# A change to a kernel

A Trainium2 kernel in Tile. Each change is traced through the code before it is run; then its result is given, and at the end why.

## The inputs

From the reference program:

~~~python
kernel_name = 'mk_adj_resnorm_d2_adj_512_b98d68'
def setup_inputs(seed: int = 0):
    np.random.seed(seed)
    _w = jnp.asarray
    def _rec_inputs():
        import jax
        import jax.numpy as jnp
        _gk = jax.random.key(seed)
        x = -0.0002928 + 1 * jax.random.normal(jax.random.fold_in(_gk, 1), (32, 512, 512), jnp.float32)
        _a = jax.random.bernoulli(jax.random.fold_in(_gk, 2), 0.0625, (512, 512))
        _a = jnp.logical_or(_a, jnp.swapaxes(_a, -1, -2))
        _a = jnp.logical_or(_a, jnp.eye(512, dtype=bool))
        _af = _a.astype(jnp.float32)
        adj = _af
        return x, adj
    x, adj = _rec_inputs()
    def _L0_gnn_setup():
        import jax, jax.numpy as jnp
        import numpy as np
        B, N, D = (4, 2048, 512)
        H, HD = (8, 64)
        key = jax.random.key(seed)
        ks = jax.random.split(key, 6)
        x = jax.random.normal(ks[0], (B, N, D), dtype=jnp.float32)
        adj = (jax.random.uniform(ks[1], (N, N)) < 0.1).astype(jnp.float32)
        adj = jnp.maximum(adj, jnp.eye(N, dtype=jnp.float32))
        s = 0.02
        Wq = jax.random.normal(ks[2], (D, H * HD), dtype=jnp.float32) * s
        Wk = jax.random.normal(ks[3], (D, H * HD), dtype=jnp.float32) * s
        Wv = jax.random.normal(ks[4], (D, H * HD), dtype=jnp.float32) * s
        bq = jnp.zeros((H * HD,), dtype=jnp.float32)
        bk = jnp.zeros((H * HD,), dtype=jnp.float32)
        bv = jnp.zeros((H * HD,), dtype=jnp.float32)
        return {'x': x, 'adj': adj, 'Wq': Wq, 'bq': bq, 'Wk': Wk, 'bk': bk, 'Wv': Wv, 'bv': bv}
    _L0_gnn_all = _L0_gnn_setup()
    _L0_gnn_in = {k: v for k, v in _L0_gnn_all.items() if k in ('Wq', 'bq', 'Wk', 'bk', 'Wv', 'bv', )}
    del _L0_gnn_all
    def _L1_gnn_setup():
        import jax, jax.numpy as jnp
        import numpy as np
        B, N, D, O = (8, 4096, 512, 512)
        key = jax.random.key(seed)
        k1, k2, k3, k4 = jax.random.split(key, 4)
        x = jax.random.normal(k1, (B, N, D), dtype=jnp.float32)
        adj = jax.random.uniform(k2, (N, N), dtype=jnp.float32)
        weight = jax.random.normal(k3, (D, O), dtype=jnp.float32) * 0.02
        bias = jax.random.normal(k4, (O,), dtype=jnp.float32) * 0.02
        return {'x': x, 'adj': adj, 'weight': weight, 'bias': bias}
    _L1_gnn_all = _L1_gnn_setup()
    _L1_gnn_in = {k: v for k, v in _L1_gnn_all.items() if k in ('weight', 'bias', )}
    del _L1_gnn_all
    return {
        "x": x,
        "adj": adj,
        "L0_gnn_Wq": _L0_gnn_in["Wq"],
        "L0_gnn_bq": _L0_gnn_in["bq"],
        "L0_gnn_Wk": _L0_gnn_in["Wk"],
        "L0_gnn_bk": _L0_gnn_in["bk"],
        "L0_gnn_Wv": _L0_gnn_in["Wv"],
        "L0_gnn_bv": _L0_gnn_in["bv"],
        "L1_gnn_weight": _L1_gnn_in["weight"],
        "L1_gnn_bias": _L1_gnn_in["bias"],
    }
~~~

## The kernel

This version passes the check below.

~~~python
from contextlib import ExitStack
import concourse.bass as bass
import concourse.tile as tile
from concourse import mybir
from concourse.masks import make_identity
from concourse._compat import with_exitstack
FP = mybir.dt.float32
FR = mybir.dt.float32r
I32 = mybir.dt.int32
U8 = mybir.dt.uint8
AF = mybir.ActivationFunctionType
ALU = mybir.AluOpType
AX = mybir.AxisListType
EPS = 1e-5
NEG = -1.0e9
P = 128
HD = 64
FACTORS = {1: ("A11", "B11"), 2: ("A12", "B21"), 3: ("S4", "B22"), 4: ("A22", "T4"),
           5: ("S1", "T1"), 6: ("S2", "T2"), 7: ("S3", "T3")}
ORDER = (1, 5, 6, 7, 2, 3, 4)
A_AT = {"A11": 0, "A12": 1, "A21": 2, "S3": 2, "A22": 3, "S1": 4, "S2": 5, "S4": 6}
B_AT = {"B11": 0, "B21": 1, "B12": 2, "T3": 2, "B22": 3, "T1": 4, "T2": 5, "T4": 6}
SQ = 32
XIN = 4
GROUP = 4
BOUND = 1.0e20
def load_row(nc, pool, v, name):
    t = pool.tile([P, v.shape[0]], FP, name=name)
    nc.sync.dma_start(t, bass.AP(tensor=v.tensor, offset=v.offset, ap=[[0, P], [1, v.shape[0]]]))
    return t
def load_col(nc, pool, v, name):
    t = pool.tile([P, v.shape[0] // P], FP, name=name)
    nc.sync.dma_start(t, v.rearrange("(c p) -> p c", p=P))
    return t
def load_weight(pool, w, name, queue):
    t = pool.tile([P, w.shape[0] // P, w.shape[1]], FP, name=name)
    queue.dma_start(t, w.rearrange("(c p) f -> p c f", p=P))
    return t
@with_exitstack
def general_kernel(ctx: ExitStack, tc, x, adj, Wq, bq, Wk, bk, Wv, bv, W1, b1, out):
    nc = tc.nc
    B, N, D = x.shape
    H = Wq.shape[1] // HD
    NB, DB = N // P, D // P
    root = float(HD) ** 0.5
    consts = ctx.enter_context(tc.tile_pool(name="g_consts", bufs=1))
    work = ctx.enter_context(tc.tile_pool(name="g_work", bufs=1))
    psum = ctx.enter_context(tc.tile_pool(name="g_psum", bufs=1, space=bass.MemoryType.PSUM))
    ident = consts.tile([P, P], FP, name="g_ident")
    make_identity(nc, ident)
    eps = consts.tile([P, 1], FP, name="g_eps")
    nc.gpsimd.memset(eps, EPS)
    wq = load_weight(consts, Wq, "g_wq", nc.scalar)
    wk = load_weight(consts, Wk, "g_wk", nc.sync)
    wv = load_weight(consts, Wv, "g_wv", nc.scalar)
    w1 = load_weight(consts, W1, "g_w1", nc.scalar)
    bq_c = load_col(nc, consts, bq, "g_bq")
    bk_c = load_col(nc, consts, bk, "g_bk")
    bv_r = load_row(nc, consts, bv, "g_bv")
    b1_r = load_row(nc, consts, b1, "g_b1")
    adj_s = consts.tile([P, NB, N], FP, name="g_adj")
    nc.sync.dma_start(adj_s, adj.rearrange("(c p) m -> p c m", p=P))
    mask = consts.tile([P, NB, N], FP, name="g_mask")
    nc.vector.tensor_scalar(mask, adj_s, 0.0, NEG * root, op0=ALU.is_equal, op1=ALU.mult)
    def transpose(dst, src):
        for c in range(NB):
            pt = psum.tile([P, NB, P], FP, name="g_pt")
            for m in range(NB):
                nc.tensor.transpose(pt[:, m, :], src[:, c, m * P:(m + 1) * P], ident)
            nc.vector.tensor_copy(dst[:, :, c * P:(c + 1) * P], pt)
    def product(dst, left, right, bias=None, col=None):
        for r in range(NB):
            pm = psum.tile([P, N], FP, name="g_pm")
            for d in range(DB):
                nc.tensor.matmul(pm, left[:, d, r * P:(r + 1) * P], right[:, d, :],
                                 start=(d == 0), stop=(d == DB - 1))
            if bias is not None:
                nc.vector.tensor_add(dst[:, r, :], pm, bias)
            elif col is not None:
                nc.vector.tensor_scalar(dst[:, r, :], pm, col[:, r:r + 1], None, op0=ALU.add)
            else:
                nc.vector.tensor_copy(dst[:, r, :], pm)
    def norm(rows):
        stat = work.tile([P, NB, 2], FP, name="g_stat")
        for c in range(NB):
            st = work.tile([P, nc.vector.BN_STATS_DIM], FP, name="g_bnst")
            nc.vector.bn_stats(st, rows[:, c, :])
            nc.vector.bn_aggr(stat[:, c, :], st)
        rstd = work.tile([P, NB], FP, name="g_rstd")
        nc.scalar.activation(rstd, stat[:, :, 1], AF.Sqrt, bias=eps)
        nc.vector.reciprocal(rstd, rstd)
        for c in range(NB):
            nc.vector.tensor_scalar(rows[:, c, :], rows[:, c, :], stat[:, c, 0:1], rstd[:, c:c + 1],
                                    op0=ALU.subtract, op1=ALU.mult)
    adjT = consts.tile([P, NB, N], FP, name="g_adjT")
    transpose(adjT, adj_s)
    with tc.For_i(0, B, 1) as b:
        rows = work.tile([P, NB, D], FP, name="g_x")
        nc.sync.dma_start(rows, x[bass.ds(b, 1)].rearrange("o (c p) d -> p (o c) d", p=P))
        flip = work.tile([P, NB, N], FP, name="g_flip")
        transpose(flip, rows)
        q = work.tile([P, NB, N], FP, name="g_q")
        k = work.tile([P, NB, N], FP, name="g_k")
        v = work.tile([P, NB, D], FP, name="g_v")
        product(q, wq, flip, col=bq_c)
        product(k, wk, flip, col=bk_c)
        product(v, flip, wv, bias=bv_r)
        for c in range(NB):
            for h in range(H):
                lanes, hp = slice((h % 2) * HD, (h % 2 + 1) * HD), h // 2
                ps = psum.tile([P, N], FP, name="g_ps")
                nc.tensor.matmul(ps, q[lanes, hp, c * P:(c + 1) * P], k[lanes, hp, :], start=True, stop=True)
                neg = work.tile([P, N], FP, name="g_neg")
                nmax = work.tile([P, 1], FP, name="g_nmax")
                total = work.tile([P, 1], FP, name="g_sum")
                nc.vector.tensor_tensor_reduce(neg, ps, mask[:, c, :], scale=-1.0 / root, scalar=3.0e38,
                                               op0=ALU.add, op1=ALU.min, accum_out=nmax)
                e = work.tile([P, 1, N], FP, name="g_e")
                nc.scalar.activation(e[:, 0, :], neg, AF.Exp, bias=nmax, scale=-1.0, accum_out=total)
                pt = psum.tile([P, NB, P], FP, name="g_pt")
                for j in range(NB):
                    nc.tensor.transpose(pt[:, j, :], e[:, 0, j * P:(j + 1) * P], ident)
                et = work.tile([P, NB, P], FP, name="g_et")
                nc.vector.tensor_copy(et, pt)
                po = psum.tile([P, HD], FP, name="g_po")
                for j in range(NB):
                    nc.tensor.matmul(po, et[:, j, :], v[:, j, h * HD:(h + 1) * HD],
                                     start=(j == 0), stop=(j == NB - 1))
                nc.vector.reciprocal(total, total)
                att = work.tile([P, HD], FP, name="g_att")
                nc.vector.tensor_scalar(att, po, total, None, op0=ALU.mult)
                row = rows[:, c, h * HD:(h + 1) * HD]
                nc.vector.tensor_add(row, row, att)
        norm(rows)
        y = work.tile([P, NB, N], FP, name="g_flip")
        product(y, rows, adjT)
        for c in range(NB):
            nc.vector.tensor_add(rows[:, c, :], rows[:, c, :], b1_r)
        z = work.tile([P, NB, D], FP, name="g_v")
        product(z, y, w1)
        nc.vector.tensor_add(rows, rows, z)
        norm(rows)
        nc.sync.dma_start(out[bass.ds(b, 1)].rearrange("o (c p) d -> p (o c) d", p=P), rows)
def gnn_resnorm_kernel(tc, *args):
    nc = tc.nc
    with tc.tile_pool(name="verdict", bufs=1) as keep:
        verdict = keep.tile([1, 1], I32, name="verdict")
        fast_kernel(tc, verdict, *args)
        amiss = nc.values_load(verdict[0:1, 0:1], min_val=0, max_val=1,
                               skip_runtime_bounds_check_because="it is a comparison's result, 0 or 1")
        with tc.If(amiss > 0):
            general_kernel(tc, *args)
@with_exitstack
def fast_kernel(ctx: ExitStack, tc, verdict, x, adj, Wq, bq, Wk, bk, Wv, bv, W1, b1, out):
    nc = tc.nc
    B, N, D = x.shape
    H = Wq.shape[1] // HD
    HP = H // 2
    NB = N // P
    DB = D // P
    assert N == 512 and D == 512 and H * HD == D
    root = float(HD) ** 0.5
    consts = ctx.enter_context(tc.tile_pool(name="consts", bufs=1))
    work = ctx.enter_context(tc.tile_pool(name="work", bufs=2))
    psum = ctx.enter_context(tc.tile_pool(name="psum", bufs=1, space=bass.MemoryType.PSUM))
    ctx.enter_context(tc.manual_schedule())
    def bank(*shape):
        return psum.tile([P, *shape], FP, name="bank", tag="bank", bufs=8)
    X, IN = {}, {}
    half = N // 2
    def load(b):
        X[b] = work.tile([P, NB, D], FP, name="xT" if b == B - 1 > 1 else "xs", bufs=1 if b == B - 1 > 1 else 2)
        nc.sync.dma_start(X[b], x[b].rearrange("(c p) d -> p c d", p=P))
    def load_blocks(b):
        for c in range(NB):
            IN[b, c] = work.tile([P, D], FP, name="xin", bufs=XIN)
            nc.sync.dma_start(IN[b, c], x[b, c * P:(c + 1) * P, :])
    def load_squares(b):
        for d in range(DB):
            IN[b, d] = work.tile([P, N // SQ, SQ], FP, name="xin", bufs=XIN)
            for i in range(P // SQ):
                cols = x[b, :, d * P + i * SQ:d * P + (i + 1) * SQ]
                nc.sync.dma_start(IN[b, d][i * SQ:(i + 1) * SQ, :, :], cols.rearrange("(j r) f -> r j f", r=SQ))
    def load_factors(w, name):
        t = consts.tile([P, 7, 2, half], FP, name=name)
        for s in range(2):
            nc.sync.dma_start(t[:, 2 * s:2 * s + 2, :, :].rearrange("p a c f -> p (a c) f"),
                              w[:, s * half:(s + 1) * half].rearrange("(c p) f -> p c f", p=P))
        return t
    load_blocks(0)
    wq = load_factors(Wq, "wq")
    bq_c = load_col(nc, consts, bq, "bq_c")
    wk = load_factors(Wk, "wk")
    bk_c = load_col(nc, consts, bk, "bk_c")
    adj_s = work.tile([P, NB, N], FP, name="yT", bufs=1)
    nc.sync.dma_start(adj_s, adj.rearrange("(c p) m -> p c m", p=P))
    wv = load_factors(Wv, "wv")
    bv_r = load_row(nc, consts, bv, "bv_r")
    if B > 1:
        load_squares(1)
    load(0)
    w1 = load_factors(W1, "w1")
    b1_r = load_row(nc, consts, b1, "b1_r")
    if B > 1:
        load(1)
    ident = consts.tile([P, P], FP, name="ident")
    make_identity(nc, ident)
    ones = consts.tile([P, 1], FP, name="ones")
    nc.gpsimd.memset(ones, 1.0)
    fold = consts.tile([P, SQ], FP, name="fold")
    nc.gpsimd.tensor_add(fold, ident[:, 0:SQ], ident[:, SQ:2 * SQ])
    for i in (2, 3):
        nc.gpsimd.tensor_add(fold, fold, ident[:, i * SQ:(i + 1) * SQ])
    eps = consts.tile([P, 1], FP, name="eps")
    nc.gpsimd.memset(eps, EPS)
    sums = consts.tile([P, NB, GROUP], FP, name="sums")
    inverses = consts.tile([P, NB, GROUP], FP, name="inverses")
    nc.gpsimd.memset(sums, 0.0)
    nc.gpsimd.memset(inverses, 0.0)
    adjT = consts.tile([P, NB, N], FR, name="adjT")
    inexact = consts.tile([P, NB], FP, name="inexact")
    gap = consts.tile([P, NB, N], U8, name="gap")
    def adjacency(c):
        pt = bank(NB, P)
        for m in range(NB):
            nc.tensor.transpose(pt[:, m, :], adj_s[:, c, m * P:(m + 1) * P], ident)
        nc.scalar.activation(adjT[:, :, c * P:(c + 1) * P], pt, AF.Copy)
        nc.vector.tensor_scalar(gap[:, :, c * P:(c + 1) * P], pt, 0.0, None, op0=ALU.is_equal)
    def look_for_low_half(c):
        kept = work.tile([P, N], FR, name="high")
        nc.scalar.activation(kept, adj_s[:, c, :], AF.Copy)
        cut = work.tile([P, N], FP, name="attT")
        nc.vector.tensor_tensor(cut, adj_s[:, c, :], kept.bitcast(FP), op=ALU.not_equal)
        nc.vector.tensor_reduce(inexact[:, c:c + 1], cut, axis=AX.X, op=ALU.add)
    XT, QT, KT, V = {}, {}, {}, {}
    def sum_weights(w, n):
        b11, b21, b12, b22, t1, t2, t4 = (w[:, i, :, :] for i in range(7))
        nc.vector.tensor_sub(*((t1, b12, b11), (b12, b22, b12), (t2, b22, t1), (t4, b21, t2))[n])
    def combine(w, bias):
        for n in range(4):
            sum_weights(w, n)
        width = bias.shape[1] // 2
        nc.vector.tensor_sub(bias[:, width:], bias[:, width:], bias[:, :width])
    def combine_rows(t):
        a11, a12, a21, _, s1, s2, s4 = (t[:, i, :, :] for i in range(7))
        nc.gpsimd.tensor_sub(s2, s1, a11)
        nc.gpsimd.tensor_sub(a21, a11, a21)
        nc.gpsimd.tensor_sub(s4, a12, s2)
    def x_transpose(b, c):
        if c == 0:
            XT[b] = work.tile([P, 7, 2, half], FP, name="xT", bufs=1)
        xt = XT[b]
        pt = bank(2, 2, P)
        for d in range(DB):
            nc.tensor.transpose(pt[:, d // 2, d % 2, :], IN[b, c][:, d * P:(d + 1) * P], ident)
        below, cols = c // 2, slice(c % 2 * P, (c % 2 + 1) * P)
        nc.scalar.activation(xt[:, 2 * below:2 * below + 2, :, cols], pt, AF.Copy)
        if below:
            nc.vector.tensor_add(xt[:, A_AT["S1"], :, cols], pt[:, 1, :, :], xt[:, A_AT["A21"], :, cols])
    def turn_squares(b, d):
        if d == 0:
            XT[b] = work.tile([P, 7, 2, half], FP, name="xT", bufs=1)
        xt = XT[b]
        nc.vector.transpose(xt[:, d // 2:d // 2 + 3:2, d % 2, :],
                            IN[b, d].rearrange("p j f -> p (j f)").rearrange("p (a n) -> p a n", a=2))
    def sum_rows(b):
        xt = XT[b]
        if b:
            nc.gpsimd.tensor_add(xt[:, A_AT["S1"], :, :], xt[:, A_AT["A21"], :, :], xt[:, A_AT["A22"], :, :])
        combine_rows(xt)
    def block_product(pm, t, w, i, turned=False):
        left, right = FACTORS[i]
        left, right = t[:, A_AT[left], :, :], w[:, B_AT[right], :, :]
        if turned:
            left, right = right, left
        for r in range(2):
            for d in range(2):
                nc.tensor.matmul(pm[:, r, :], left[:, d, r * P:(r + 1) * P], right[:, d, :],
                                 start=(d == 0), stop=(d == 1))
    def project(b, which, i):
        w, bias, store = {"q": (wq, bq_c, QT), "k": (wk, bk_c, KT), "v": (wv, bv_r, V)}[which]
        values = which == "v"
        if i == 1:
            store[b] = [work.tile([P, NB, half] if values else [P, 2, N], FP, name=which, bufs=3 if values else 2) for _ in range(2)]
        if values:
            c11, c12 = (t[:, 0:2, :] for t in store[b])
            c21, c22 = (t[:, 2:4, :] for t in store[b])
        else:
            c11, c12 = (t[:, :, 0:half] for t in store[b])
            c21, c22 = (t[:, :, half:] for t in store[b])
        pm = bank(2, half)
        block_product(pm, XT[b], w, i, turned=not values)
        add = nc.vector.tensor_add
        if i in (1, 5):
            out_, s = (c11, 0) if i == 1 else (c22, 1)
            if values:
                add(out_, pm, bias[:, None, s * half:(s + 1) * half].to_broadcast([P, 2, half]))
            else:
                for r in range(2):
                    nc.scalar.activation(out_[:, r, :], pm[:, r, :], AF.Identity,
                                         bias=bias[:, 2 * s + r:2 * s + r + 1])
        elif i == 6:
            add(c12, pm, c11)
        elif i == 7:
            add(c21, pm, c12)
            nc.gpsimd.tensor_add(c12, c12, c22)
            nc.gpsimd.tensor_add(c22, c22, c21)
        else:
            into = {2: c11, 3: c12, 4: c21}[i]
            add(into, pm, into)
    def flips(b):
        return [(turn_squares if b else x_transpose, b, c) for c in range(NB)] + [(sum_rows, b)] if b < B else []
    def projections(b):
        if b >= B:
            return []
        units = [(project, b, which, i) for which in "qkv" for i in ORDER]
        for n in (5, 12):
            units[n:n + 4] = units[n + 2:n + 4] + units[n:n + 2]
        return units
    STAT, RSTD, SHIFT, HIGH, LOW = {}, {}, {}, {}, {}
    def statistics(b, which, c):
        if b + which not in STAT:
            STAT[b + which] = work.tile([P, 2 * NB, 2], FP, name="stat", bufs=3)
            RSTD[b + which] = work.tile([P, 2 * NB], FP, name="rstd", bufs=3)
            SHIFT[b + which] = work.tile([P, 2 * NB], FP, name="shift", bufs=3)
        st = work.tile([P, nc.vector.BN_STATS_DIM], FP, name="bnst")
        nc.vector.bn_stats(st, X[b][:, c, :])
        nc.vector.bn_aggr(STAT[b + which][:, which * NB + c, :], st)
    def square_root(t, slots):
        nc.scalar.activation(RSTD[t][:, slots], STAT[t][:, slots, 1], AF.Sqrt, bias=eps)
    def invert_root(t, slots):
        rstd = RSTD[t][:, slots]
        nc.vector.reciprocal(rstd, rstd)
        nc.vector.scalar_tensor_tensor(SHIFT[t][:, slots], STAT[t][:, slots, 0], -1.0, rstd,
                                       op0=ALU.mult, op1=ALU.mult)
    def normalise(t, slot):
        row = X[t - slot // NB][:, slot % NB, :]
        nc.scalar.activation(row, row, AF.Identity, bias=SHIFT[t][:, slot:slot + 1],
                             scale=RSTD[t][:, slot:slot + 1])
    def split_high(b, d):
        if b == B - 2 and d > 1:
            both = work.tile([P, 2, NB, P], FR, name="k", bufs=2)
            high, low = both[:, 0, :, :], both[:, 1, :, :]
        else:
            high = work.tile([P, NB, P], FR, name="high")
            low = work.tile([P, NB, P], FR, name="low")
        HIGH[b, d], LOW[b, d] = high, low
        nc.scalar.activation(high, X[b][:, :, d * P:(d + 1) * P], AF.Copy)
    def split_low(b, d):
        cols = X[b][:, :, d * P:(d + 1) * P]
        nc.vector.tensor_sub(LOW[b, d], cols, HIGH[b, d].bitcast(FP))
        nc.gpsimd.tensor_add(cols, cols, b1_r[:, None, d * P:(d + 1) * P].to_broadcast([P, NB, P]))
    def split(b, d):
        split_high(b, d)
        split_low(b, d)
    def store(b, blocks=None):
        for c in blocks or ():
            nc.sync.dma_start(out[b, c * P:(c + 1) * P, :], X[b][:, c, :])
        if blocks is None:
            nc.sync.dma_start(out[b].rearrange("(c p) d -> p c d", p=P), X[b])
    def turn_over(b):
        store(b - 2)
        load(b)
    YT, MIX = {}, {}
    def aggregate(b, d):
        if d == 0:
            YT[b] = work.tile([P, 7, 2, half], FP, name="yT", bufs=1)
        yt = YT[b]
        pm = bank(2, half)
        parts = [part[:, m, :] for part in (LOW.pop((b, d)), HIGH.pop((b, d))) for m in range(NB)]
        for n, part in enumerate(parts):
            nc.tensor.matmul(pm.rearrange("p a n -> p (a n)"), part, adjT[:, n % NB, :],
                             start=(n == 0), stop=(n == 2 * NB - 1))
        nc.scalar.activation(yt[:, d // 2:d // 2 + 3:2, d % 2, :], pm, AF.Copy)
        if d >= 2:
            nc.vector.tensor_add(yt[:, A_AT["S1"], d % 2, :], pm[:, 1, :], yt[:, A_AT["A21"], d % 2, :])
        if d == DB - 1:
            combine_rows(yt)
    def split_rows(b, c):
        high = HIGH[b, c] = work.tile([P, D], FR, name="high")
        low = LOW[b, c] = work.tile([P, D], FR, name="low")
        row = X[b][:, c, :]
        nc.scalar.activation(high, row, AF.Copy)
        nc.vector.tensor_sub(low, row, high.bitcast(FP))
    def add_bias(b, c):
        nc.vector.tensor_add(X[b][:, c, :], X[b][:, c, :], b1_r)
    def aggregate_rows(b):
        yt = YT[b] = work.tile([P, 7, 2, half], FP, name="yT", bufs=1)
        banks = [bank(2, half) for _ in range(DB)]
        for c in range(NB):
            for d, pm in enumerate(banks):
                for part in (LOW[b, c], HIGH[b, c]):
                    nc.tensor.matmul(pm.rearrange("p a n -> p (a n)"), part[:, d * P:(d + 1) * P], adjT[:, c, :],
                                     start=(c == 0 and part is LOW[b, c]), stop=(c == NB - 1 and part is HIGH[b, c]))
        for d, pm in enumerate(banks):
            block = yt[:, d // 2:d // 2 + 3:2, d % 2, :]
            if d % 2:
                nc.vector.tensor_copy(block, pm)
            else:
                nc.scalar.activation(block, pm, AF.Copy)
            if d >= 2:
                nc.vector.tensor_add(yt[:, A_AT["S1"], d % 2, :], pm[:, 1, :], yt[:, A_AT["A21"], d % 2, :])
        combine_rows(yt)
    def convolve(b, i):
        pm = bank(2, half)
        block_product(pm, YT[b], w1, i)
        x11, x12, x21, x22 = (X[b][:, 2 * r:2 * r + 2, s * half:(s + 1) * half] for r in range(2) for s in range(2))
        if i == 1:
            MIX[b] = work.tile([P, 2, half], FP, name="mix", tag="q" if b >= B - 3 else "low", bufs=2)
            nc.scalar.activation(MIX[b], pm, AF.Copy)
        if i in (6, 7):
            nc.vector.tensor_add(MIX[b], pm, MIX[b])
            for block in (x12,) if i == 6 else (x22, x21):
                nc.gpsimd.tensor_add(block, block, MIX[b])
        for block in {1: (x11,), 5: (x12, x22), 2: (x11,), 3: (x12,), 4: (x21,)}.get(i, ()):
            nc.vector.tensor_add(block, pm, block)
    def aggregation(b):
        return [[(f, b, d) for d in range(DB)] if b >= 0 else [] for f in (split, aggregate)]
    def convolution(b):
        return [(convolve, b, i) for i in (1, 2, 5, 6, 7, 3, 4)] if b >= 0 else []
    E, ES, AT, PART, INVERSE = {}, {}, {}, {}, {}
    PAIRS = GROUP // 2
    def scores(b, g):
        later = []
        for hp in range(g * PAIRS, (g + 1) * PAIRS):
            for j in range(NB):
                e = E[b, hp, j] = work.tile([P, 2, N], FP, name="e", bufs=8)
                ps = [bank(N) for _ in range(2)]
                for s in range(2):
                    lanes = slice(s * HD, (s + 1) * HD)
                    keys, queries = KT[b][hp // 2][lanes, hp % 2, :], QT[b][hp // 2][lanes, hp % 2, :]
                    nc.tensor.matmul(ps[s], keys[:, j * P:(j + 1) * P], queries, start=True, stop=True)
                for s in range(2):
                    nc.vector.scalar_tensor_tensor(e[:, s, :], gap[:, j, :], NEG * root, ps[s],
                                                   op0=ALU.mult, op1=ALU.add)
                nc.scalar.activation(e, e, AF.Exp, scale=1.0 / root)
            added = [(add_exponentials, b, hp, j) for j in range(1, NB)]
            if hp % PAIRS:
                later = added
            else:
                run(added)
        return later
    def add_exponentials(b, hp, j):
        if j == 1:
            ES[b, hp] = work.tile([P, 2, N], FP, name="es", bufs=PAIRS)
        nc.gpsimd.tensor_add(ES[b, hp], ES[b, hp] if j > 1 else E[b, hp, 0], E[b, hp, j])
    def attend(b, hp):
        po = bank(N)
        for j in range(NB):
            e = E.pop((b, hp, j))
            for s in range(2):
                h = 2 * (hp % 2) + s
                values = V[b][hp // 2][:, j, h * HD:(h + 1) * HD]
                nc.tensor.matmul(po[s * HD:(s + 1) * HD, :], values, e[:, s, :],
                                 start=(j == 0), stop=(j == NB - 1))
        AT[b, hp] = work.tile([P, N], FP, name="attT")
        nc.scalar.activation(AT[b, hp], po, AF.Copy)
    def fold_squares(b, hp):
        if hp % PAIRS == 0:
            PART[b, hp // PAIRS] = work.tile([P, GROUP, N // SQ], FP, name="part")
        es = ES.pop((b, hp))
        for s in range(2):
            square = work.tile([P, N // SQ, SQ], FP, name="square", bufs=1)
            nc.vector.transpose(square.rearrange("p j f -> p (j f)"), es[:, s, :])
            nc.vector.tensor_reduce(PART[b, hp // PAIRS][:, 2 * (hp % PAIRS) + s, :], square, axis=AX.X, op=ALU.add)
    def add_up(b, g):
        part = PART.pop((b, g)).rearrange("p h (j i) -> p i j h", i=P // SQ)
        pm = bank(NB, GROUP)
        for i in range(P // SQ):
            nc.tensor.matmul(pm[i * SQ:(i + 1) * SQ, :, :], fold, part[:, i, :, :], start=True, stop=True,
                             tile_position=(0, i * SQ))
        inverse = INVERSE[b, g] = work.tile([P, NB, GROUP], FP, name="inverse")
        nc.vector.reciprocal(inverse, pm)
        nc.vector.tensor_add(sums, pm, sums)
        nc.gpsimd.tensor_add(inverses, inverses, inverse)
    def residual(b, hp):
        at = AT.pop((b, hp))
        pt = bank(NB, 2, HD)
        for c in range(NB):
            nc.tensor.transpose(pt[:, c, :, :], at[:, c * P:(c + 1) * P], ident)
        first = 2 * hp % GROUP
        inverse = INVERSE[b, 2 * hp // GROUP][:, :, first:first + 2]
        nc.vector.tensor_mul(pt, pt, inverse[:, :, :, None].to_broadcast([P, NB, 2, HD]))
        cols = X[b][:, :, hp * P:(hp + 1) * P]
        nc.vector.tensor_add(cols, pt.rearrange("p c s d -> p c (s d)"), cols)
        if hp == HP - 1 and b < B - 1:
            for c in range(NB):
                statistics(b, 0, c)
    def judge():
        seen = consts.tile([P, 3], FP, name="seen")
        nc.vector.tensor_reduce(seen[:, 0:1], sums, axis=AX.XY, op=ALU.add)
        nc.vector.tensor_reduce(seen[:, 1:2], inverses, axis=AX.XY, op=ALU.add)
        nc.vector.tensor_reduce(seen[:, 2:3], inexact, axis=AX.X, op=ALU.add)
        well = consts.tile([P, 3], FP, name="well")
        nc.vector.tensor_scalar(well[:, 0:2], seen[:, 0:2], BOUND, None, op0=ALU.is_le)
        nc.vector.tensor_scalar(well[:, 2:3], seen[:, 2:3], 0.0, None, op0=ALU.is_equal)
        nc.vector.tensor_mul(well[:, 0:1], well[:, 0:1], well[:, 1:2])
        nc.vector.tensor_mul(well[:, 0:1], well[:, 0:1], well[:, 2:3])
        return well[:, 0:1]
    def run(units):
        for unit in units:
            unit[0](*unit[1:])
    run(flips(0))
    combine(wq, bq_c)
    first = projections(0)
    run(first[:5])
    combine(wk, bk_c)
    run(first[5:9])
    combine(wv, bv_r)
    for c in range(NB):
        adjacency(c)
        run(first[9 + c:10 + c])
    run(first[13:16])
    later = scores(0, 0)
    run(first[16:18] + later + first[18:])
    def norm(t, which):
        if t - which < 0:
            return []
        lo, hi = which * NB, (which + 1) * NB
        return [(square_root, t, slice(lo, hi)), (invert_root, t, slice(lo, hi))] + [
            (normalise, t, slot) for slot in range(lo, hi)]
    def folds(b, g):
        return [(fold_squares, b, hp) for hp in range(g * PAIRS, (g + 1) * PAIRS)]
    def survey(b):
        return [(statistics, b, 1, c) for c in range(NB)] if b >= 0 else []
    def weighed(units):
        weight = {project: 0.5, aggregate: 0.55, x_transpose: 0.13, convolve: 0.5}
        return [(u, weight.get(u[0], 0.0)) for u in units]
    def units_of(b):
        made, turned = projections(b + 1), flips(b + 2)
        splits, gathered = aggregation(b - 1)
        young, old, seen = norm(b - 1, 0) if b < B - 1 else [], norm(b - 1, 1), survey(b - 2)
        ready = [(turn_over, b)] if 1 < b < B - 1 else []
        if b == B - 1:
            older = convolution(b - 2)
            lows = [(split_low, b - 1, d) for d in range(DB - 1)]
            units = weighed(lows[:2] + older[:3] + lows[2:] + splits[3:] + older[3:5] + folds(b, 1)[:1] + older[5:] + gathered[:2]
                            + folds(b, 1)[1:] + gathered[2:] + seen)
            return units, [sum(w for _, w in units)] * 2
        if old:
            both = [[(f, b - 1, slice(0, 2 * NB))] for f in (square_root, invert_root)]
            behind = [seen[:2], seen[2:]] + both + [old[2:4], old[4:] + ready] + [[u] for u in young[2:]]
        else:
            behind = [ready] + [[u] for u in young]
        if b == 0:
            behind = [[]] + [[(sum_weights, w1, n)] for n in range(4)] + [[(look_for_low_half, c)] for c in range(NB)]
        behind += [[] for _ in range(11 - len(behind))] + [splits[:1], [], splits[1:2]]
        behind += [[] for _ in range(16 - len(behind))]
        units = []
        for k, unit in enumerate(made[:16]):
            units += [unit] + behind[k]
        first = sum(w for _, w in weighed(units))
        values = made[16:]
        units += values[:3] + gathered[:1] + splits[2:3] + gathered[1:2] + values[3:] + splits[3:]
        if b == B - 2 > 0:
            units += [(load, B - 1)]
        units += gathered[2:3] + turned[:1] + gathered[3:]
        convolved = convolution(b - 1) if b < B - 2 else []
        for k in range(7):
            units += convolved[k:k + 1] + (turned[k + 1:k + 2] if k < 3 else turned[4:] if k == 4 else [])
        units = weighed(units)
        return units, [first, sum(w for _, w in units)]
    GROUPS = H // GROUP
    groups = [(b, g) for b in range(B) for g in range(GROUPS)]
    for i, (b, g) in enumerate(groups):
        if g == 0:
            units, ends = units_of(b)
            done = 0.0
        def release():
            run(later)
            later.clear()
        def work_until(part):
            nonlocal done
            begin = ends[g - 1] if g else 0.0
            while units and (units[0][1] == 0 or done < begin + (ends[g] - begin) * part - 0.3):
                unit, w = units.pop(0)
                if unit[0] == fold_squares and unit[2] % PAIRS:
                    release()
                run([unit])
                done += w
                if unit[0] == (project if b < B - 1 else convolve):
                    if b == B - 1 or unit[3] == 7:
                        release()
        for hp in range(g * PAIRS, (g + 1) * PAIRS):
            attend(b, hp)
        if i == len(groups) - 1:
            add_up(b, g)
            break
        first_folds = folds(b, g)
        run(first_folds[:1] + flips(1) if i == 0 else first_folds)
        later = scores(*groups[i + 1])
        if i == 0:
            run(first_folds[1:])
            work_until(0.2)
        add_up(b, g)
        if g == 0 and b + 2 < B:
            load_squares(b + 2)
        work_until((0.6 if b != B - 2 else 1.0) if g else 0.85)
        for hp in range(g * PAIRS, (g + 1) * PAIRS):
            residual(b, hp)
        work_until(1.0)
        if g == GROUPS - 1:
            run([u for u, _ in units])
            if b == B - 2:
                run(norm(b, 0) + [(split_high, b, d) for d in range(DB - 1)])
        release()
    t = B - 1
    rest, last = convolution(t - 1), convolution(t)
    for hp in range(HP - PAIRS, HP):
        residual(t, hp)
    run(rest[:1])
    old, seen = norm(t - 1, 1), survey(t - 1)
    run(old[:1] + rest[1:2] + old[1:])
    if t > 1:
        store(t - 2)
    for c in range(NB):
        statistics(t, 0, c)
    ahead = norm(t, 0)
    run(ahead[:1] + rest[2:3] + ahead[1:2])
    for c in range(NB):
        run(ahead[2 + c:3 + c] + rest[3 + c:4 + c])
        split_rows(t, c)
    run(rest[3 + NB:])
    for c in range(NB):
        add_bias(t, c)
    run(seen[:2])
    aggregate_rows(t)
    halves = {}
    def half_statistics(c, s):
        if c not in halves:
            halves[c] = work.tile([P, 2, nc.vector.BN_STATS_DIM], FP, name="halves", bufs=NB)
        nc.vector.bn_stats(halves[c][:, s, :], X[t][:, c, s * half:(s + 1) * half])
    old = norm(t, 1)
    beside = {1: seen[2:], 2: old[:2], 5: old[2:3], 6: old[3:5], 7: old[5:]}
    for unit in last:
        run([unit] + beside.get(unit[2], []))
        if unit[2] == 2:
            well = judge()
        if unit[2] == 7 and t > 0:
            store(t - 1)
        for c, s in {2: ((0, 0), (1, 0)), 3: ((2, 1), (3, 1), (0, 1), (1, 1)), 4: ((2, 0), (3, 0))}.get(unit[2], ()):
            half_statistics(c, s)
            if (c < 2) == (s == 1):
                if t + 1 not in STAT:
                    for table, name, shape in ((STAT, "stat", (2 * NB, 2)), (RSTD, "rstd", (2 * NB,)),
                                               (SHIFT, "shift", (2 * NB,))):
                        table[t + 1] = work.tile([P, *shape], FP, name=name, bufs=3)
                nc.vector.bn_aggr(STAT[t + 1][:, NB + c, :], halves[c])
        ready = {3: (0, 1), 4: (2, 3)}.get(unit[2], ())
        if ready:
            slots = slice(NB + ready[0], NB + ready[1] + 1)
            square_root(t + 1, slots)
            invert_root(t + 1, slots)
            for c in ready:
                normalise(t + 1, NB + c)
                store(t, [c])
    pm = bank(N)
    nc.tensor.matmul(pm[0:1, 0:1], well, ones[:, 0:1], start=True, stop=True)
    nc.vector.tensor_scalar(verdict, pm[0:1, 0:1], P - 0.5, None, op0=ALU.is_lt)
_INS = ["x", "adj", "L0_gnn_Wq", "L0_gnn_bq", "L0_gnn_Wk", "L0_gnn_bk", "L0_gnn_Wv", "L0_gnn_bv",
        "L1_gnn_weight", "L1_gnn_bias"]
def kernel(**inputs):
    import numpy as np
    import concourse.bacc as bacc
    from concourse.bass_utils import run_bass_kernel_spmd
    nc = bacc.Bacc("TRN2", target_bir_lowering=False, num_devices=1)
    arrays, args = {}, []
    for name in _INS:
        a = np.ascontiguousarray(inputs[name])
        arrays[f"in_{name}_dram"] = a
        args.append(nc.dram_tensor(f"in_{name}_dram", a.shape, mybir.dt.from_np(a.dtype), kind="ExternalInput").ap())
    shape = arrays["in_x_dram"].shape
    args.append(nc.dram_tensor("out_dram", shape, FP, kind="ExternalOutput").ap())
    with tile.TileContext(nc) as tc:
        gnn_resnorm_kernel(tc, *args)
    r = run_bass_kernel_spmd(nc, [arrays], core_ids=[0])
    return r.results[0]["out_dram"]
~~~

## The check

Each version is built for the chip and then run in the instruction-level simulator with its race detector on. The run must end, and the outputs must be finite and agree with the reference within bounds. A version can fail by a data race, a semaphore race, a deadlock, NaN or inf, wrong values, a read of memory that it has not written, or a refusal by the build. The simulator fills memory that was never written with NaN and refuses most reads of bytes that still belong to an earlier tile. Tile gives a tile its slot at its first write; tiles of one tag take their slots in the order in which the code first writes them, while other ready work may be reordered; a deadlock over slots is found when the kernel is built.

## Change 1, to the kernel above

~~~diff
--- before.py
+++ after.py
@@ -418,7 +418,7 @@
         return [[(f, b, d) for d in range(DB)] if b >= 0 else [] for f in (split, aggregate)]
     def convolution(b):
         return [(convolve, b, i) for i in (1, 2, 5, 6, 7, 3, 4)] if b >= 0 else []
-    E, ES, AT, PART, INVERSE = {}, {}, {}, {}, {}
+    E, ES, AT, SQUARES, PART, INVERSE = {}, {}, {}, {}, {}, {}
     PAIRS = GROUP // 2
     def scores(b, g):
         later = []
@@ -453,16 +453,17 @@
                 values = V[b][hp // 2][:, j, h * HD:(h + 1) * HD]
                 nc.tensor.matmul(po[s * HD:(s + 1) * HD, :], values, e[:, s, :],
                                  start=(j == 0), stop=(j == NB - 1))
+        SQUARES[b, hp] = work.tile([P, 2, N], FP, name="e", bufs=8)
         AT[b, hp] = work.tile([P, N], FP, name="attT")
         nc.scalar.activation(AT[b, hp], po, AF.Copy)
     def fold_squares(b, hp):
         if hp % PAIRS == 0:
-            PART[b, hp // PAIRS] = work.tile([P, GROUP, N // SQ], FP, name="part")
-        es = ES.pop((b, hp))
-        for s in range(2):
-            square = work.tile([P, N // SQ, SQ], FP, name="square", bufs=1)
-            nc.vector.transpose(square.rearrange("p j f -> p (j f)"), es[:, s, :])
-            nc.vector.tensor_reduce(PART[b, hp // PAIRS][:, 2 * (hp % PAIRS) + s, :], square, axis=AX.X, op=ALU.add)
+            PART[b, hp // PAIRS] = work.tile([P, GROUP, N // SQ], FP, name="part", bufs=1)
+        square = SQUARES.pop((b, hp))
+        nc.vector.transpose(square.rearrange("p s n -> p (s n)"), ES.pop((b, hp)).rearrange("p s n -> p (s n)"))
+        heads = slice(2 * (hp % PAIRS), 2 * (hp % PAIRS) + 2)
+        nc.vector.tensor_reduce(PART[b, hp // PAIRS][:, heads, :], square.rearrange("p s (j f) -> p s j f", f=SQ),
+                                axis=AX.X, op=ALU.add)
     def add_up(b, g):
         part = PART.pop((b, g)).rearrange("p h (j i) -> p i j h", i=P // SQ)
         pm = bank(NB, GROUP)
@@ -534,8 +535,7 @@
         if b == B - 1:
             older = convolution(b - 2)
             lows = [(split_low, b - 1, d) for d in range(DB - 1)]
-            units = weighed(lows[:2] + older[:3] + lows[2:] + splits[3:] + older[3:5] + folds(b, 1)[:1] + older[5:] + gathered[:2]
-                            + folds(b, 1)[1:] + gathered[2:] + seen)
+            units = weighed(lows[:2] + older[:3] + lows[2:] + splits[3:] + older[3:5] + older[5:] + gathered + seen)
             return units, [sum(w for _, w in units)] * 2
         if old:
             both = [[(f, b - 1, slice(0, 2 * NB))] for f in (square_root, invert_root)]
@@ -574,8 +574,6 @@
             begin = ends[g - 1] if g else 0.0
             while units and (units[0][1] == 0 or done < begin + (ends[g] - begin) * part - 0.3):
                 unit, w = units.pop(0)
-                if unit[0] == fold_squares and unit[2] % PAIRS:
-                    release()
                 run([unit])
                 done += w
                 if unit[0] == (project if b < B - 1 else convolve):
@@ -583,15 +581,13 @@
                         release()
         for hp in range(g * PAIRS, (g + 1) * PAIRS):
             attend(b, hp)
+        folded = folds(b, g)
         if i == len(groups) - 1:
+            run(folded)
             add_up(b, g)
             break
-        first_folds = folds(b, g)
-        run(first_folds[:1] + flips(1) if i == 0 else first_folds)
+        run(folded[:1] + flips(1) + folded[1:] if i == 0 else folded)
         later = scores(*groups[i + 1])
-        if i == 0:
-            run(first_folds[1:])
-            work_until(0.2)
         add_up(b, g)
         if g == 0 and b + 2 < B:
             load_squares(b + 2)
@@ -626,9 +622,10 @@
     run(seen[:2])
     aggregate_rows(t)
     halves = {}
+    spare = work.tile([P, NB, 2, nc.vector.BN_STATS_DIM], FP, name="part", bufs=1)
     def half_statistics(c, s):
         if c not in halves:
-            halves[c] = work.tile([P, 2, nc.vector.BN_STATS_DIM], FP, name="halves", bufs=NB)
+            halves[c] = spare[:, c, :, :]
         nc.vector.bn_stats(halves[c][:, s, :], X[t][:, c, s * half:(s + 1) * half])
     old = norm(t, 1)
     beside = {1: seen[2:], 2: old[:2], 5: old[2:3], 6: old[3:5], 7: old[5:]}
~~~

### Trace

1. The hunks in order.
 - Hunk 1 adds a dict `SQUARES`.
 - Hunk 2: `attend` makes a `[P, 2, N]` tile of tag `e` (bufs=8). `fold_squares` puts `part` at bufs=1, drops tag `square`, and does one 1024-wide transpose and one reduce per head pair.
 - Hunk 3 takes `folds(b, 1)` out of the units of `b == B - 1`.
 - Hunk 4 drops the `release()` before an odd fold.
 - Hunk 5 runs both folds after `attend` in every group, before the next `scores`, and drops `work_until(0.2)` at i = 0.
 - Hunk 6 replaces four `halves` tiles with slices of one tile `spare` of tag `part`.

2. Names and pops. `SQUARES[b, hp]` is set in `attend(b, hp)`, and `folds(b, g)` covers the same two hp: for g=0 hp 0 and 1, for g=1 hp 2 and 3. Every `SQUARES.pop` therefore finds its key, provided no fold runs before its attend. The only such fold was in the units of b=31, and hunk 3 takes it out. No group folds twice: b=31, g=1 now folds only in the branch `if i == len(groups) - 1: run(folded)`. The precedence of `run(folded[:1] + flips(1) + folded[1:] if i == 0 else folded)` puts the whole sum under the condition, so `flips(1)` runs once.

3. Are the exponential sums complete when the odd fold reads `ES`? `scores` runs the adds for the even hp at once and returns those for the odd hp as `later`.
 - For group (0,0), `run(first[16:18] + later + first[18:])` issues them before the loop.
 - For a middle group such as (5,1), `later` comes from `scores` in iteration (5,0). It is issued by a project unit with `unit[3] == 7`, or at the latest by the closing `release()` of that iteration.
 - For (31,1), the first convolve unit in iteration (31,0), or that same closing `release()`, issues them.
 
 The `release()` dropped in hunk 4 served a fold inside the units, and none remains there. The trace order is write then read, so Tile draws the Pool-to-Vector wait.

4. Slots of tag `e`. One group first-writes 8 score tiles, then 2 squares, then the 8 tiles of the next group. The `tile()` call in `attend` takes nothing; the first write is `nc.vector.transpose(square...)`.
 - First trip: E(0,0,0..3) and E(0,1,0..3) fill 8 slots. Square (0,0) needs one of them free. The readers of E(0,0,0) are the two `attend` matmuls and the add with j=1, all issued earlier.
 - Square (0,1) takes a second slot. The eight tiles of `scores(0, 1)` use the remaining six plus the two squares' slots, which come free after each reduce, and the reduces are issued before `scores`.
 - Middle groups repeat this. The last group writes two squares and no further score tile.
 
 Every wait points back to earlier code, so this tag has no cycle.

5. Does that chain close through another tag? The reduce needs the one `part` slot, whose previous owner is read by the `add_up` matmuls of the previous group. Those were issued after `scores(*groups[i + 1])` and before this group's folds. That `add_up` needs a bank, and the banks before it are drained by the `scalar_tensor_tensor` instructions, whose `e` slots depend on still earlier folds. Everything again points backward. `PART` is written for heads 0-1 and 2-3 before `PART.pop` reads it in `add_up`, so all 4 × 16 elements exist.

6. Tag `es` has bufs=2. Both folds of group i now come before `scores` of group i+1, so the two sums are released before the new ones are first written. At i = 0 the odd fold moves earlier, which only eases this. At b=31 the fold of group 1 comes later, but no further `es` tile exists to need its slot.

7. The missing `work_until(0.2)`. It ran three projections (done 0, 0.5 and 1.0 against 1.3). These now run under `work_until(0.85)`, limit 8 × 0.85 − 0.3 = 6.5, so the same 13 projections are done by its end. They need `XT[1]`, made by `flips(1)` before them. `load_squares(2)` needs `xin` slots read by `turn_squares(1, d)`, still issued earlier.
 A suspicion here is `look_for_low_half`: `cut` takes tag `attT` (2 slots) while AT(0,0) and AT(0,1) are live until `residual`. It follows `made[5]` to `made[8]`, after the third projection, so it sat after the 0.2 point and before `residual` in the passing code too. Its slot wait reaches forward to `residual`. `residual` needs `INVERSE` and banks, neither of which depends on `cut`, and `add_up` has only moved ahead of more units. The hunk adds no link to it.

8. The units of b=31. The fold units weighed 0, so the sums and limits stay. The tail is four aggregates of 0.55 and then `seen`. Before the last aggregate, done is total − 0.55, below total − 0.3, so it runs, and the zero-weight `seen` units follow. Nothing is left behind at the `break`. Each aggregate still follows its splits: `lows` and `splits[3:]` are ahead of `gathered`.

9. Values of the fold. `es` is `[P, 2, 512]`, flattened to 1024 columns, 32 blocks of 32. 512 is a multiple of 32, so no block crosses the two heads. The Trainium skill's VectorE page gives the transpose as independent 32×32 blocks in SBUF, so block s·16+j is what two separate calls gave. The view `p s (j f) -> p s j f` is [128, 2, 16, 32]; reducing X gives [128, 2, 16], which matches `heads` of width 2: 0:2 for even hp, 2:4 for odd. The input has three free dimensions, within the four step/count pairs of the SBUF page. Head order in `part` is unchanged for `p h (j i) -> p i j h`.
 Source and destination are different tags, so there is no in-place overlap. For the Vector read-after-write between transpose and reduce, which the VectorE page warns is unsafe without a semaphore, Tile tracks the same tile and emits the wait.

10. `spare`. It holds 4 × 2 × 6 fp32 = 192 bytes under a tag whose other tile is 256 bytes. Its first write is the first `half_statistics`, after the `add_up` of group (31,1), whose matmuls read the last `part`. No later `part` is made, so the slot is never asked back.
 Reads: after unit 2, (0,0) and (1,0) are written. After unit 3 come (2,1), (3,1), (0,1), (1,1), with aggregation only at (0,1) and (1,1). After unit 4, (2,0) and (3,0) complete blocks 2 and 3. Each `bn_aggr` sees both its halves written, and the slice `[P, 2, 6]` has the old tile's shape. No unwritten byte is read.

11. Space only shrinks: `square`, one `part` slot and the four `halves` go, and `e` keeps its size of 4096 bytes per slot.

12. Weighing. No hunk yields a failure in the printed lines. The riskiest new access is the transpose writing a square into an `e` slot that PE and Pool were reading. It is closed by both `attend` calls and the end-of-iteration `release()` being issued before `run(folded...)`, with Tile's release wait between. Remaining doubt lies in an unprinted limit on the 1024-wide transpose. The forecast is that the version passes.

Verdict before the run: it passes the check (chance of passing: 88 in 100).

### Result

The version passed the check. It also gave the right result on a Trainium2 chip.

## Why change 1 passed

A near version deadlocked:

~~~text
DeadlockException: Deadlock detected!
Tile e_452 (needed by I-535, InstStreamTranspose from kernel.py::463) is waiting for a slot of tag 'e' (without tag= or offset=, a tile's tag is its name) of pool 'work' (bufs=8); all of that tag's slots are held by e_467, e_475, e_483, e_491, e_503, e_511, e_519, e_527.
Tile xin_1004 (needed by I-1005, InstDMACopy from kernel.py::183) is waiting for a slot of tag 'xin' (without tag= or offset=, a tile's tag is its name) of pool 'work' (bufs=4); all of that tag's slots are held by xin_570, xin_575, xin_580, xin_585.
If the tiles on a line above must be live at the same time, raise bufs= for their tag or give some of them another tag.
[cut]
~~~

From that version to this one:

~~~diff
--- before.py
+++ after.py
@@ -587,9 +587,6 @@
             add_up(b, g)
             break
-        run(folded[:1] + flips(1) if i == 0 else folded)
+        run(folded[:1] + flips(1) + folded[1:] if i == 0 else folded)
         later = scores(*groups[i + 1])
-        if i == 0:
-            run(folded[1:])
-            work_until(0.2)
         add_up(b, g)
         if g == 0 and b + 2 < B:
~~~

The sensitive place is group (0,0). `attend` now makes each square as a tile of tag `e` (bufs=8), but the slot is taken at the first write, the transpose in `fold_squares`. `run(folded[:1] + flips(1) + folded[1:] if i == 0 else folded)` puts both transposes before `scores(*groups[i + 1])`. The squares then take slots of the finished group's eight E tiles, and the next eight score tiles wait only on earlier work.

The near version ran `folded[1:]` after `scores`. Its message shows `e_452`, needed by I-535, an InstStreamTranspose, waiting while eight other `e` tiles hold every slot. They are likely the score tiles of group (0,1).

Those slots come free only after `attend` of hp 2 and 3. Its `po = bank(N)` comes behind the bank of `add_up(0, 0)` in tag order. That `add_up` reads `PART`, which needs the reduce of the very square that has no slot. That closing path is likely, since the message names only the waiting tile and the holders. The `xin` line is likely a consequence.

The rule is the stated one: a slot is given at first write, in code order within a tag, and all eight were held. Before the change the odd fold could follow `scores`, because `square` had its own tag.

The trace in hindsight. The forecast was right. Step 4 decided it: the slot is taken at the transpose, and "the reduces are issued before `scores`". Step 5 carried the wait through `part` and the banks.

One slip, in step 4: "The readers of E(0,0,0) are the two `attend` matmuls and the add with j=1". The in-place `nc.scalar.activation(e, e, AF.Exp, scale=1.0 / root)` reads it too, also issued earlier, so the finding stands.

Step 7 recounts correctly: limits 1.3 and 6.5, three and 13 projections. Step 10's 192 bytes rest on a `BN_STATS_DIM` of 6, which is not printed. The result settles the doubt over the 1024-wide transpose, on the chip as well, and the `cut` wait of step 7 for the build.

To carry over. When a scratch tile is moved into a tag whose every slot is filled by the next group's tiles, check that its first write stands before theirs in the code, in the first-trip special case too, and that no holder's release depends on that scratch.
